# A change to a kernel

A Trainium2 kernel in raw Bass. Each change is traced through the code before it is run; then its result is given, and at the end why.

## The inputs

From the reference program:

~~~python
kernel_name = 'mk_xattn_ffn_d2_seqx_r8_ec6e37'
~~~

The reference program's inputs, by name, type and shape:

~~~text
x: float32 [4, 512, 128]
ctx_1024: float32 [4, 154, 128]
mask_BxS2_if0: int32 [4, 154]
L0_xattn_Wk: float32 [128, 128]
L0_xattn_bk: float32 [128]
L0_xattn_Wv: float32 [128, 128]
L0_xattn_bv: float32 [128]
L0_xattn_Wq: float32 [128, 128]
L0_xattn_bq: float32 [128]
L0_xattn_Woff: float32 [80, 128]
L0_xattn_boff: float32 [80]
L0_xattn_Wo: float32 [128, 128]
L0_xattn_bo: float32 [128]
L0_ffn_gate_w: float32 [32, 128]
L0_ffn_w1: float32 [32, 128, 96]
L0_ffn_w3: float32 [32, 128, 96]
L0_ffn_w2: float32 [32, 96, 128]
L0_ffn_e_bias: float32 [32]
L1_xattn_Wq: float32 [16, 128, 8]
L1_xattn_bq: float32 [16, 8]
L1_xattn_Wk: float32 [16, 128, 8]
L1_xattn_bk: float32 [16, 8]
L1_xattn_Wv: float32 [16, 128, 8]
L1_xattn_bv: float32 [16, 8]
L1_xattn_gamma: float32 [128]
L1_xattn_beta: float32 [128]
L1_ffn_gate_W: float32 [8, 128]
L1_ffn_W_gate: float32 [8, 512, 128]
L1_ffn_W_up: float32 [8, 512, 128]
L1_ffn_W_down: float32 [8, 128, 512]
~~~

## The kernel

This version passes the check below. Parts that the changes do not touch are left out, as marked.

~~~python
import math
from collections import namedtuple
from contextlib import ExitStack
import concourse.bass as bass
from concourse import mybir
F32 = mybir.dt.float32
F32R = mybir.dt.float32r
BF16 = mybir.dt.bfloat16
I32 = mybir.dt.int32
U32 = mybir.dt.uint32
ALU = mybir.AluOpType
ACT = mybir.ActivationFunctionType
AX_X = mybir.AxisListType.X
P = 128
B, S, D = 4, 512, 128
M = 154
H, HD = 16, 8
NK = 5
QT = S // P
GH = 4
NG = H // GH
HK = H * NK
CW = 162
E0, I0, K0 = 32, 96, 4
# ... lines 25 to 30 left out
TOKENS = B * S
# ... lines 32 to 41 left out
HALVES = (slice(0, 2), slice(2, 4))
# ... lines 43 to 56 left out
POST_USES = ("ctxT", "y", "xnT", "lg", "rank")
T0 = K0 * TOKENS // P + E0
REGION = TOKENS + P
# ... lines 60 to 69 stand in the diff
CHUNKS = F1D // P
TILES = K1 * TOKENS // P + E1 - 1
PAD_ROW = K1 * TOKENS
SCALED_RESULTS = ((2, (0, 1)), (3, (0, 1)))
GATHERED = [16 * K0 * B] * QT + [0] * 2
SCATTERED = [16 * K0 * NT // 2] * 2 + [0]
# ... lines 76 to 109 left out
EXPERT_LOADS = 8
# ... lines 111 to 113 left out
TABLE_IN_RANGE = "the tile table is made on the chip: row sums of tile counts bounded by the shapes, and an expert held to the last one"
Norm = namedtuple("Norm", "st mv var log rstd shift")
_OUTS = [((B, S, D), "float32")]
class Steps:
    def __init__(self, eng, sem):
        self.eng, self.sem, self.n = eng, sem, 0
    def tick(self, ins):
        self.n += 1
        return ins.then_inc(self.sem, 1)
# ... lines 123 to 125 left out
    def link(self, ins):
        self.tick(ins)
        self.settle()
def seq_kernel(nc, a, out):
    ctx = ExitStack()
    with ctx:
# ... lines 132 to 136 left out
        index = nc.dram_tensor("index", [2, HK, S], BF16).ap()
        xs = nc.dram_tensor("xs", [XS_ROWS, D], F32).ap()
# ... lines 139 to 142 left out
        pcol = sb("pcol", [P, 8 + GH])
# ... lines 144 to 170 left out
        irow = sb("irow", [P, P])
# ... lines 172 to 175 left out
        ebase = sb("ebase", [P, E0])
        cx = sb("cx", [D, B, CW])
        XR = sb("XR", [P, NT, D])
# ... lines 179 to 185 left out
        efill = sb("efill", [P, E0])
        efilli = sb("efilli", [1, E0], I32)
        nil = sb("nil", [P, D])
# ... lines 189 to 225 left out
        rsc = ssb("rsc", [P, QT, E0])
# ... lines 227 to 230 left out
        roh = ssb("roh", [P, QT, K0, E0])
        rtmp = ssb("rtmp", [P, QT, K0, E0])
        rmask = ssb("rmask", [P, QT + 1, E0], BF16)
        rsum = ssb("rsum", [P, 2, QT])
# ... lines 235 to 238 left out
        Kbd = ksb("Kbd", [P, B, NG, GH, 160], F32R)
        Kb2 = ksb("Kb2", [P, B, NG, P], F32R)
# ... lines 241 to 245 left out
        psb = lambda name, shape, dt=F32: sb(name, shape, dt, p_ctx)
        tn = psb("tn", [P, 4, E0])
# ... lines 248 to 253 stand in the diff
            khi = sb("khi", [P, 2 * B, NG // 2, M], F32R, key_ctx)
        x0 = psb("x0", [P, XB0, D])
        x0h = psb("x0h", [D, 2, 2 * P], F32R)
        x0l = psb("x0l", [D, 2, 2 * P], F32R)
        s0 = psb("s0", [P, 2, 2, I0])
# ... lines 259 to 265 stand in the diff
            w0r = sb("w0r", [D, E0 * 2 * I0], F32, raw_ctx)
        w0l = psb("w0l", [D, E0 * 2 * I0], F32R)
        wd0 = psb("wd0", [I0, E0 * D])
# ... lines 269 to 273 left out
        yb = asb("yb", [P, 2, QT, K0, D])
# ... lines 275 to 380 left out
        def _(sp):
            sp.dma_start(XR[:, 0:QT], a["x"][0:1].rearrange("a (t p) d -> p (a t) d", p=P)).then_inc(s["consts_in"], 16)
# ... lines 383 to 388 left out
            for dst_, src in consts:
                sp.dma_start(dst_, src).then_inc(s["consts_in"], 16)
# ... lines 391 to 395 left out
            for dst_, src in late:
                sp.dma_start(dst_, src).then_inc(s["late_in"], 16)
            sp.wait_ge(s["consts_made"], 2)
            spare = xs[E0 * REGION:E0 * REGION + E0 * P].rearrange("(c p) d -> p c d", p=P)
            def load_experts(n):
                cols = slice(n * E0 * 2 * I0 // EXPERT_LOADS, (n + 1) * E0 * 2 * I0 // EXPERT_LOADS)
                down = slice(n * E0 * D // EXPERT_LOADS, (n + 1) * E0 * D // EXPERT_LOADS)
                rows = slice(n * E0 // EXPERT_LOADS, (n + 1) * E0 // EXPERT_LOADS)
                sp.dma_start(w0r[:, cols], a["w0"][:, cols]).then_inc(s["experts0_in"], 16)
                sp.dma_start(wd0[:, down], a["wd0"][:, down]).then_inc(s["experts0_in"], 16)
                sp.dma_start(spare[:, rows], nil[:].unsqueeze(1).to_broadcast([P, E0 // EXPERT_LOADS, D])).then_inc(s["fill_out"], 16)
            def store_index(b):
                sp.wait_ge(s["index_ready"], b + 1)
                sp.dma_start(index[b % 2], ibf[:]).then_inc(s["index_out"], 16)
            def spread(g):
                b, n = divmod(g, STEPS)
                if n == 0:
                    sp.wait_ge(s["index_out"], 16 * (b + 1))
                if g >= SLOTS_OH:
                    sp.wait_ge(s["g_ps"], g - SLOTS_OH + 1)
                rows = index[b % 2, GH * n:GH * n + GH]
                landed = s["oh_in%d" % (g % SLOTS_OH)]
                sp.dma_start(oh[:, g % SLOTS_OH, 0:GH, :], rows.unsqueeze(0).to_broadcast([P, GH, S])).then_inc(landed, 16)
                sp.dma_start(oh[:, g % SLOTS_OH, GH, :], rows.unsqueeze(0).to_broadcast([P // GH, GH, S])).then_inc(landed, 16)
            store_index(0)
            for g in range(ALL_STEPS):
                b, n = divmod(g, STEPS)
                if n == INDEX_STEP and b + 1 < B:
                    store_index(b + 1)
# ... lines 425 to 446 stand in the diff
                sp.wait_ge(s["x0_ps"], m - XPAIRS + 1)
                for i in (2 * m, 2 * m + 1):
                    load_tile(i)
            def store_rows(b):
                sp.wait_ge(s["xn3_ready"], b + 1)
                if b:
                    sp.wait_ge(s["xrows_out"], 16 * b)
                sp.dma_start(xrows[b * S:(b + 1) * S].rearrange("(t p) d -> p t d", p=P), xn3[:, b % 2]).then_inc(s["xrows_out"], 16)
            sp.wait_ge(s["y0_ps"], PAIRS)
            sp.wait_ge(s["x2_ready"], 1)
            sp.dma_start(wg1r[:], a["wg1"]).then_inc(s["expert_in"], 16)
            sp.dma_start(wu1r[:], a["wu1"]).then_inc(s["expert_in"], 16)
            for b in range(B - 1):
                store_rows(b)
            sp.wait_ge(s["ot_ps"], B * NG)
            sp.wait_ge(s["ot_ev"], B * NG)
            sp.dma_start(wd1[:], a["wd1"]).then_inc(s["expert_in"], 16)
            store_rows(B - 1)
            for j in range(YBUFS):
                sp.wait_ge(s["scattered%d" % j], SCATTERED[j] + 16 * len(range(j, TILES, YBUFS)))
            results = zrows[0:PAD_ROW].rearrange("(k c p) d -> p k c d", k=K1, p=P)
            for b in range(B):
                sp.dma_start(zb[:, b, 0], results[:, 0, b * QT:(b + 1) * QT]).then_inc(s["z_in%d" % b], 16)
            for b in range(B):
                sp.wait_ge(s["x_sum"], b + 1)
                sp.dma_start(out[b:b + 1].rearrange("a (t p) d -> p (a t) d", p=P), XR[:, b * QT:(b + 1) * QT])\
                  .then_inc(s["out_in"], 16)
            sp.wait_ge(s["out_in"], 16 * B)
        @block.gpsimd
        def _(pool):
            pool.memset(nil[:], 0.0).then_inc(s["consts_made"], 1)
# ... lines 478 to 482 left out
            def prep(b, n):
# ... lines 484 to 489 left out
                if n == 3:
                    if b == 0:
                        pool.wait_ge(s["late_in"], 16 * N_LATE)
                        pool.tensor_copy(irowb[:], irow[:]).then_inc(s["consts_made"], 1)
                        pool.tensor_copy(upperb[:], upper[:]).then_inc(s["consts_made"], 1)
                        pool.memset(onesb[:], 1.0).then_inc(s["consts_made"], 1)
                        for i in range(2):
                            pool.tensor_scalar(bmask[:, i], bqk1[:, i], pcol[:, 3 + i:4 + i], None, ALU.mult).then_inc(s["consts_made"], 1)
                    pool.wait_ge(s["xn0_ready"], b + 1)
                    rows = XR[:, b * QT:(b + 1) * QT]
                    pool.tensor_tensor(rows, rows, bo[:].unsqueeze(1).to_broadcast([P, QT, D]), ALU.add).then_inc(s["bias_added"], 1)
                for i, (at, _, ch) in enumerate(table_slots(b, 11, 13)):
                    if n == at:
# ... lines 503 to 506 left out
                        pool.tensor_tensor(tabr, tabf, tt[:, 0, ch], ALU.subtract).then_inc(s["tab_split"], 1)
                        pool.wait_ge(s["tab_split"], 2 * b + i + 1)
                        c.link(pool.tensor_copy(tt[:, 1, ch], tabr))
                        pool.tensor_tensor(tt[:, 2, ch], tabr, tt[:, 1, ch], ALU.subtract).then_inc(s["tab_ready"], 1)
# ... lines 511 to 563 left out
            for n in range(QT * K0):
                scatter_rows(B - 1, n)
            for z in (V2d[:], NMp[:]):
                pool.memset(z, 0.0).then_inc(s["zeros_made"], 1)
# ... lines 568 to 573 stand in the diff
            def gather_results(b, n):
                if b:
                    pool.wait_ge(s["x2_ready"], b)
                t = n // 2
                for k in range(n % 2 * 2, n % 2 * 2 + 2):
                    pool.indirect_dma_start(yb[:, b % 2, t, k, :], None, ys[:],
                                            bass.IndirectOffsetOnAxis(ap=yrow0[:, QT * b + t, k:k + 1], axis=0))\
                        .then_inc(s["gathered%d" % t], 16)
            def add_results(b, n):
                y = yb[:, b % 2]
                if n < 2:
                    half = slice(2 * n, 2 * n + 2)
                    for t in (2 * n, 2 * n + 1):
                        pool.wait_ge(s["gathered%d" % t], 16 * K0 * (b + 1))
# ... lines 588 to 590 left out
                else:
                    c.link(pool.tensor_tensor(y[:, :, 0], y[:, :, 0], y[:, :, 1], ALU.add))
                    rows = XR[:, b * QT:(b + 1) * QT]
                    pool.tensor_tensor(rows, rows, y[:, :, 0], ALU.add).then_inc(s["x2_ready"], 1)
            def add_beta(b):
                rows = XR[:, b * QT:(b + 1) * QT]
                pool.wait_ge(s["xn2_ready"], b + 1)
                pool.tensor_tensor(rows, rows, beta[:].unsqueeze(1).to_broadcast([P, QT, D]), ALU.add).then_inc(s["beta_added"], 1)
            def add_attention(b):
                rows = XR[:, b * QT:(b + 1) * QT]
# ... lines 601 to 605 left out
                pool.tensor_tensor(rows, rows, att[:, b % 2], ALU.add).then_inc(s["x3_ready"], 1)
            def split_expert(n):
# ... lines 608 to 615 left out
                pool.tensor_tensor(low[:, cols], raw[:, cols], high[:, cols].bitcast(F32), ALU.subtract).then_inc(s["experts1_split"], 1)
# ... lines 617 to 633 left out
            def gather(i):
                if i >= XBUFS:
                    pool.wait_ge(s["xg_ps"], i - XBUFS + 1)
                pool.indirect_dma_start(xg[:, i % XBUFS, :], None, xrows[:],
                                        bass.IndirectOffsetOnAxis(ap=tok[:, i:i + 1], axis=0)).then_inc(s["gathered%d" % (i % XBUFS)], 16)
# ... lines 639 to 651 left out
        def _(act):
# ... lines 653 to 662 left out
            def prep(b, n):
                rows = XR[:, b * QT:(b + 1) * QT]
                if n == 1:
                    deviation(NA, "0", b + 1)
                if n == 2:
                    norm_apply(NA, rows, xn0, b, "xn0").then_inc(s["xn0_ready"], 1)
# ... lines 669 to 678 left out
            def keys(i):
                act.wait_ge(s["k_ps"], i + 1)
                for j in range(2):
                    g = 2 * (i % 2) + j
                    src, bias = PS[:, KV_BANKS[i % 2], j * 256:j * 256 + M], bqk1[:, 1, g:g + 1]
                    act.activation(ktmp[:, i, j, :], src, ACT.Identity, bias=bias)
                    last = act.activation(khi[:, i, j, :], src, ACT.Identity, bias=bias)
                last.then_inc(s["k_ev"], 1)
            def spread_bands(i):
                b, gs_ = i // 2, slice(i % 2 * 2, i % 2 * 2 + 2)
                act.wait_ge(s["key_sums"], i + 1)
                for j in range(GH // 2, GH):
                    last = act.mul(Kbd[:, b, gs_, j, 0:M], ktmp[:, i], pcol[:, 8 + j:9 + j])
                last.then_inc(s["kbd_ready"], 1)
            def values(b):
                act.wait_ge(s["v_ps"], b + 1)
                act.copy(V1[:, b], PS[:, VALUE_BANKS[b % 2], :]).then_inc(s["v_ev"], 1)
            def post(b, n):
# ... lines 697 to 701 left out
                if n == 14:
                    if b >= 2:
                        act.wait_ge(s["scattered%d" % (b % 2)], 16 * QT * K0 * (b // 2))
# ... lines 705 to 708 left out
                if n == 16:
# ... lines 710 to 714 left out
                    act.activation(rsc[:], rsc[:], ACT.Exp, scale=-1.0).then_inc(s["scored"], 1)
            def last_post():
# ... lines 717 to 721 left out
                for h, ts in enumerate(HALVES):
                    deviation(NB, "1", B + h, ts)
                for h, ts in enumerate(HALVES):
# ... lines 725 to 727 left out
                for h, ts in enumerate(HALVES):
                    act.wait_ge(s["post_ps"], first + 6 + h + 1)
                    lg = PS[:, LG_BANKS[h], ts.start * E0:ts.stop * E0].rearrange("p (t e) -> p t e", e=E0)
# ... lines 731 to 737 stand in the diff
                tail = oh[:, slot, GH, :]
                act.wait_ge(s["oh_in%d" % slot], 32 * (g // SLOTS_OH + 1))
                logs.link(act.activation(tail, tail, ACT.Abs, bias=pcol[:, 1:2], scale=-1.0))
                act.activation(tail, tail, ACT.Relu, bias=pcol[:, 6:7], scale=-1.0).then_inc(s["oh_tail"], 1)
# ... lines 742 to 747 left out
            for g in steps():
# ... lines 749 to 772 left out
                if g >= HIGH_FIRST and (g - HIGH_FIRST) % 3 == 0 and (g - HIGH_FIRST) // 3 < HIGH_PIECES:
                    cols = piece((g - HIGH_FIRST) // 3, HIGH_PIECES)
# ... lines 775 to 788 stand in the diff
                spread_bands(i)
            act.preload_act_table_set("silu_and_others")
# ... lines 791 to 795 left out
            def tail_values(b):
                bank = PS[:, KV_BANKS[b % 2], :]
                act.wait_ge(s["v_ps"], B + b + 1)
                act.wait_ge(s["zeros_made"], 1)
                for j in range(GH):
# ... lines 801 to 806 stand in the diff
                    high_pair(m + 1)
                if m < PAIRS:
# ... lines 809 to 933 left out
        def _(dve):
# ... lines 935 to 954 left out
            def prep(b, n):
                rows = XR[:, b * QT:(b + 1) * QT]
# ... lines 957 to 988 left out
                if n == "floor":
# ... lines 990 to 995 left out
                    dve.tensor_tensor(dxf[:], v0[:], v1[:], ALU.subtract).then_inc(s["index_ready"], 1)
                for i, (at, use, ch) in enumerate(table_slots(b, 11, 13)):
                    if n == at:
# ... lines 999 to 1006 left out
                        dve.tensor_tensor(t4[:, :, :, 1, :], ps[:, 1], t4[:, :, :, 0, :], ALU.subtract).then_inc(s["tab_f"], 1)
# ... lines 1008 to 1024 left out
            def post(b, n):
                rows = XR[:, b * QT:(b + 1) * QT]
                if n == 11:
                    dve.wait_ge(s["post_ps"], post_use(b, "y") + 1)
                    dve.wait_ge(s["bias_added"], b + 1)
                    dve.tensor_tensor(rows, rows, PS[:, 2, :].rearrange("p (t d) -> p t d", t=QT), ALU.add).then_inc(s["post_read"], 1)
# ... lines 1031 to 1047 left out
                if n == 20:
                    with nc.allow_low_precision("sums of zeros and ones, at most one"):
                        dve.reduce_sum(rmask[:, 0:QT, :], roh[:].rearrange("p t k e -> p t e k"), AX_X).then_inc(s["mask_ready"], 1)
# ... lines 1051 to 1057 left out
                if n == 23:
# ... lines 1059 to 1061 left out
                    dve.tensor_tensor(efill[:], efill[:], rank[:, QT, :], ALU.add).then_inc(s["post_read"], 1)
# ... lines 1063 to 1067 left out
            def low_weights(i):
                cols = piece(i, LOW_PIECES)
                dve.wait_ge(s["experts0_high"], HIGH_PIECES)
                dve.tensor_tensor(w0l[:, cols], w0r[:, cols], w0h[:, cols].bitcast(F32), ALU.subtract).then_inc(s["experts0_low"], 1)
            def last_post():
                b, first = B - 1, len(POST_USES) * (B - 1)
                rows = XR[:, b * QT:(b + 1) * QT]
# ... lines 1075 to 1086 left out
                dve.wait_ge(s["scattered%d" % (b % 2)], 16 * QT * K0 * (b // 2))
                for h, ts in enumerate(HALVES):
                    dve.wait_ge(s["rs1"], B + h)
                    for t in range(ts.start, ts.stop):
                        last = dve.tensor_scalar(xn1[:, b % 2, t, :], rows[:, t, :], NB.mv[:, t, 0:1], NB.rstd[:, t:t + 1],
# ... lines 1092 to 1097 stand in the diff
                    c.link(dve.tensor_tensor(rbi[:, ts], rsc[:, ts], eb0[:].unsqueeze(1).to_broadcast([P, 2, E0]), ALU.add))
                    for t in range(ts.start, ts.stop):
# ... lines 1100 to 1105 left out
                    c.link(dve.tensor_tensor(roh[:, ts], irow[:, 0:E0].unsqueeze(1).unsqueeze(1).to_broadcast(shape),
                                             rif[:, ts, 0:K0].unsqueeze(3).to_broadcast(shape), ALU.is_equal))
                def masks(ts):
                    with nc.allow_low_precision("sums of zeros and ones, at most one"):
                        dve.reduce_sum(rmask[:, ts, :], roh[:, ts].rearrange("p t k e -> p t e k"), AX_X).then_inc(s["mask_ready"], 1)
                def rows_of(h, ts):
# ... lines 1112 to 1114 left out
                    c.link(dve.tensor_tensor(rpos[:, ts], rank[:, ts, :], efill[:].unsqueeze(1).to_broadcast([P, 2, E0]), ALU.add))
                    c.link(dve.tensor_tensor(rtmp[:, ts], roh[:, ts], rpos[:, ts].unsqueeze(2).to_broadcast([P, 2, K0, E0]), ALU.mult))
                    c.link(dve.reduce_sum(rowf[:, mine, :], rtmp[:, ts], AX_X))
                    dve.tensor_copy(row0[:, mine, :], rowf[:, mine, :]).then_inc(s["rows_made"], 1)
                    c.tick(dve.tensor_copy(chosen[:, mine, :], rif[:, ts, 0:K0]))
                    return rank
# ... lines 1121 to 1139 stand in the diff
            def peak(q):
                dve.wait_ge(s["sc_raw"], q + 1)
                dve.reduce_max(sm[:, 0, :], sc[:].rearrange("p k q -> p q k"), AX_X).then_inc(s["peak_ready"], 1)
            def share(q):
                dve.wait_ge(s["sc_exp"], q + 1)
                c.link(dve.reduce_sum(sm[:, 1, :], ee[:].rearrange("p k q -> p q k"), AX_X))
                dve.reciprocal(sm[:, 2, :], sm[:, 1, :]).then_inc(s["share_ready"], 1)
            def combine(q):
# ... lines 1148 to 1151 left out
                dve.reduce_sum(ctok[:, :, g * GH * HD:(g + 1) * GH * HD],
                               vv[:, q % 3].rearrange("p (t j) c k s -> p t (j c) (k s)", t=QT), AX_X).then_inc(s["comb_done"], 1)
# ... lines 1154 to 1185 left out
            def one_hot(g):
# ... lines 1187 to 1189 left out
                dve.tensor_scalar(main, main, pcol[:, 0:1], None, ALU.is_equal).then_inc(s["oh_main"], 1)
            for g in range(OH_LEAD):
                one_hot(g)
            for g in steps():
# ... lines 1194 to 1221 left out
                        prep(b, part)
                for b, n in posts:
# ... lines 1224 to 1239 stand in the diff
            c.tick(dve.tensor_scalar(ttab[:, 1:2], ttab[:, 3:4], float(E0 - 1), None, ALU.min))
            c.tick(dve.scalar_tensor_tensor(out=ttab[:, 0:1], in0=pcol[:, 0:1], scalar=float(P), in1=ttab[:, 0:1], op0=ALU.mult, op1=ALU.add))
# ... lines 1242 to 1244 left out
            dve.tensor_copy(tabi[:], PS[0:1, 1, 0:2 * P].rearrange("p (v i) -> p v i", v=2)).then_inc(s["tables_made"], 1)
            ids = chosen[:].rearrange("p t k -> p (t k)")
# ... lines 1247 to 1256 stand in the diff
                dve.wait_ge(s["k_ev"], i + 1)
                dve.scalar_tensor_tensor(out=ktmp[:, i], in0=khi[:, i].bitcast(F32), scalar=pcol[:, 4:5], in1=ktmp[:, i],
# ... lines 1259 to 1268 stand in the diff
                if n // 2 == 0:
                    c.link(dve.tensor_tensor(tsel[:, part], ids[:, part].unsqueeze(2).to_broadcast(shape),
                                             irow[:, 0:E0].unsqueeze(1).to_broadcast(shape), ALU.is_equal))
                if n // 2 == 1:
                    c.link(dve.tensor_tensor(tsel[:, part], tsel[:, part], skip.unsqueeze(1).to_broadcast(shape), ALU.mult))
                if n // 2 == 2:
                    c.link(dve.reduce_sum(ids[:, part], tsel[:, part], AX_X))
                if n == 5:
                    dve.tensor_tensor(yrow0[:].rearrange("p t k -> p (t k)"), back, ids, ALU.subtract).then_inc(s["yrows_made"], 1)
            def low_pair(m):
# ... lines 1279 to 1281 left out
                dve.tensor_tensor(x0l[:, m % 2, :], PS[:, 0, 0:2 * P], x0h[:, m % 2, :].bitcast(F32), ALU.subtract).then_inc(s["x0l_ready"], 1)
            low_pair(0)
            for m in range(PAIRS + 2):
                if m + 1 < PAIRS:
                    low_pair(m + 1)
                if m < PAIRS:
                    dve.wait_ge(s["s0_ready"], m + 1)
                    if m >= 2:
# ... lines 1290 to 1295 stand in the diff
                    u = m - 2
                    dve.wait_ge(s["y0_ps"], u + 1)
# ... lines 1298 to 1301 left out
            for t in range(QT):
                if t == 0:
                    dve.wait_ge(s["zeros_made"], 2)
                dve.wait_ge(s["gathered%d" % t], 16 * K0)
# ... lines 1306 to 1313 left out
            def maxima(b, j):
                for n, (kind, g, t) in enumerate(MAX_UNITS):
# ... lines 1316 to 1325 left out
                    dve.reduce_max(nmx[:, t, :], src, AX_X).then_inc(s["mx_used"], 1)
                    if t == QT - 1:
# ... lines 1328 to 1331 left out
                        dve.scalar_tensor_tensor(out=nm[:, :, :, 25], in0=nmx[:], scalar=-1.0, in1=nmh[:].bitcast(F32),
                                                 op0=ALU.mult, op1=ALU.subtract).then_inc(s["nm_ready"], 1)
# ... lines 1334 to 1356 left out
            for r in range(FRONT_FIRST, PERIOD * (B - 1) + BACK_LAST + 1):
# ... lines 1358 to 1367 left out
                for b in reversed(range(B)):
                    q = r - PERIOD * b
                    rows = XR[:, b * QT:(b + 1) * QT]
# ... lines 1371 to 1373 left out
                    if q == -9:
                        if b:
                            dve.wait_ge(s["side_read"], SIDE["xn2T", b - 1, 0] + 1)
                        norm_apply(NA, rows, xn2, "0", B + b + 1).then_inc(s["xn2_ready"], 1)
# ... lines 1378 to 1398 left out
                    if q == 22:
                        if b >= 2:
                            dve.wait_ge(s["xrows_out"], 16 * (b - 1))
                        norm_apply(NC, rows, xn3[:, b % 2], "3", b + 1).then_inc(s["xn3_ready"], 1)
# ... lines 1403 to 1418 left out
            for it in range(SINK):
                if it in SHIFTED:
# ... lines 1421 to 1424 left out
                    dve.tensor_tensor(sR[:], sR[:], over_experts(m), ALU.subtract).then_inc(s["sk_row_in"], 1)
# ... lines 1426 to 1428 left out
                    if it == 0:
                        dve.reduce_max(scol[:, 0, :], sR[:].rearrange("p t e -> p e t"), AX_X).then_inc(s["sk_part_max"], 1)
                        dve.wait_ge(s["columns_turned"], 2)
                        dve.reduce_max(smx[:], PS[0:E1, 0, 0:P], AX_X).then_inc(s["sk_col_max"], 1)
# ... lines 1433 to 1437 left out
                if it == 0:
                    dve.wait_ge(s["sk_col_spread"], 1)
                    dve.tensor_tensor(sQ[:], sR[:], over_tokens(PS[:, 0, P:P + E1]), ALU.subtract).then_inc(s["sk_col_in"], 1)
# ... lines 1441 to 1446 left out
                dve.reduce_sum(scol[:, 5, :], sE[:].rearrange("p t e -> p e t"), AX_X).then_inc(s["sk_part_sum"], 1)
# ... lines 1448 to 1452 left out
                if it in SCALED:
                    dve.wait_ge(s["sk_col_sum"], it + 1)
                    dve.reciprocal(inverse, totals).then_inc(s["sk_col_inv"], 1)
# ... lines 1456 to 1477 left out
            ntile, start = tcnt[:, 0, :], tcnt[:, 1, :]
# ... lines 1479 to 1505 left out
            dve.tensor_tensor(tiles_of[:, :, 2, :], tiles_of[:, :, 0, :],
                              irow[:, 0:K1 * NT].unsqueeze(2).to_broadcast(wide), ALU.mult).then_inc(s["tiles_made"], 1)
# ... lines 1508 to 1523 left out
            def low_rows(i):
# ... lines 1525 to 1527 left out
                dve.tensor_tensor(xgl[:, i % 2, :], PS[:, 0, 0:P], xgh[:, i % 2, :].bitcast(F32), ALU.subtract).then_inc(s["xgl_ready"], 1)
# ... lines 1529 to 1543 left out
            for i in range(B):
                dve.wait_ge(s["z_in%d" % i], 16 * K1)
                scaled = dict(SCALED_RESULTS).get(i, ())
                if scaled:
                    dve.wait_ge(s["z_scaled"], [b for b, _ in SCALED_RESULTS].index(i) + 1)
                rows = XR[:, i * QT:(i + 1) * QT]
                for k in range(K1):
                    if k in scaled:
                        last = dve.tensor_tensor(rows, rows, zb[:, i, k], ALU.add)
                    for t in range(0 if k in scaled else QT):
                        row = i * QT + t
# ... lines 1555 to 1560 left out
        def _(pe):
# ... lines 1562 to 1565 left out
            def prep(b, n):
# ... lines 1567 to 1588 left out
                for at, use, ch in table_slots(b, 10, 12):
                    if n == at:
# ... lines 1591 to 1594 left out
                        for i in range(2):
                            rows = ctail[:, i, :] if ch else cx[:, b, i:i + P]
# ... lines 1597 to 1608 left out
            def keys(i):
                b, n = divmod(i, 2)
                if i == 0:
                    pe.wait_ge(s["vv_used"], ALL_STEPS)
                if i >= 2:
                    pe.wait_ge(s["k_ev"], i - 1)
                for j in range(2):
                    g = 2 * n + j
                    last = pe.matmul(PS[:, KV_BANKS[i % 2], j * 256:j * 256 + M], wk1[:, g * P:(g + 1) * P], cx[:, b, 1:1 + M],
                                     start=True, stop=True)
                last.then_inc(s["k_ps"], 1)
            def values(b):
                if b >= 2:
                    pe.wait_ge(s["v_ev"], b - 1)
                bank = PS[:, VALUE_BANKS[b % 2], :]
                pe.matmul(bank, cx[:, b, 1:1 + P], wv1[:], start=True, stop=False)
                pe.matmul(bank, vrow[:, 1:1 + P], bv1[:], start=False, stop=True).then_inc(s["v_ps"], 1)
# ... lines 1626 to 1659 left out
            def last_post():
# ... lines 1661 to 1671 left out
                for h, ts in enumerate(HALVES):
# ... lines 1673 to 1676 left out
                for h, ts in enumerate(HALVES):
                    pe.wait_ge(s["post_read"], first + 2 + h + 1)
                    for t in range(ts.start, ts.stop):
# ... lines 1680 to 1686 stand in the diff
                    rank = PS[:, RANK_BANKS[h], 0:(QT + 1) * E0].rearrange("p (t e) -> p t e", e=E0)
                    pe.matmul(rank[:, ts.start:end], upperb[:], rmask[:, ts.start:end], start=True, stop=False, skip_group_check=True)
                    for t in range(ts.stop if h else ts.start + 1):
                        at = max(t + 1, ts.start)
# ... lines 1691 to 1701 stand in the diff
                o = PS[:, 5 + g % 2, :]
                if n == 0:
# ... lines 1704 to 1736 left out
                    post(b, n)
            last_post()
            pe.wait_ge(s["table_ready"], 1)
# ... lines 1740 to 1745 stand in the diff
            pe.wait_ge(s["tables_made"], 2)
            pe.wait_ge(s["experts0_high"], HIGH_PIECES)
            pe.wait_ge(s["experts0_low"], LOW_PIECES)
            def turn_pair(m):
# ... lines 1750 to 1752 left out
                for i in (2 * m, 2 * m + 1):
                    last = pe.transpose(PS[:, 0, (i % 2) * P:(i % 2 + 1) * P], x0[:, i % XB0, :], ident[:])
# ... lines 1755 to 1761 left out
            pe.wait_ge(s["k_ev"], 2 * B)
            def experts_of(m):
# ... lines 1764 to 1771 stand in the diff
                if m < PAIRS:
                    pe.wait_ge(s["x0h_ready"], m + 1)
# ... lines 1774 to 1776 left out
                    for i in range(2):
                        xh, xl = x0h[:, m % 2, i * P:(i + 1) * P], x0l[:, m % 2, i * P:(i + 1) * P]
                        o = PS[:, 1 + m % 2, i * 2 * I0:(i + 1) * 2 * I0]
                        w = bass.ds(expert[2 * m + i] * (2 * I0), 2 * I0)
# ... lines 1781 to 1814 left out
            def maxima(b, j):
                for n, (kind, g, t) in enumerate(MAX_UNITS):
                    if n // 2 - 1 != j:
                        continue
                    u = N_MAX * b + n
                    bank = MAX_BANKS[u % 2]
                    if n == 0:
                        pe.wait_ge(s["kbd_ready"], 4 * B)
                    if u >= 2:
                        pe.wait_ge(s["mx_used"], u - 1)
                    elif u == 0:
                        pe.wait_ge(s["v_ev"], 2 * B)
                    if kind == "turn":
# ... lines 1828 to 1846 left out
            def scores(b, g, part):
                u = NG * b + g
                q = qf[:, b % 2, g, :]
# ... lines 1850 to 1856 stand in the diff
                        last = pe.matmul(PS[:, h - 2, :], Kbd[:, b, g, h, 0:P], q, start=True, stop=True)
                    last.then_inc(s["s_b"], 1)
                    pe.matmul(PS[:, 5, :], Kb2[:, b, g, :], q, start=True, stop=True).then_inc(s["s_c"], 1)
                if part == 1:
                    pe.wait_ge(s["e_b"], u + 1)
                    for h in range(2):
                        last = pe.matmul(PS[:, h, :], Kbd[:, b, g, h, 0:P], q, start=True, stop=True)
# ... lines 1864 to 1983 left out
def _layout(x, ctx_1024, mask_BxS2_if0, **w):
# ... lines 1985 to 2007 left out
    a["irow"] = np.tile(np.arange(P, dtype=f), (P, 1))
# ... lines 2009 to 2044 left out
    a["ebase"] = np.tile(REGION * np.arange(E0, dtype=f), (P, 1))
# ... lines 2046 to 2066 left out
~~~

## The check

Each version is built for the chip and then run in the instruction-level simulator with its race detector on. The run must end, and the outputs must be finite and agree with the reference within bounds. A version can fail by a data race, a semaphore race, a deadlock, NaN or inf, wrong values, a read of memory that it has not written, or a refusal by the build. The simulator fills memory that was never written with NaN and refuses most reads of bytes that still belong to an earlier tile.

## Change 1, to the kernel above

~~~diff
--- before.py
+++ after.py
@@ -60,10 +60,11 @@
 XS_ROWS = E0 * REGION + T0 * P
 PAIRS = T0 // 2
 XPAIRS, YPAIRS = 6, 3
-TAIL_PAIR = 1
+TAIL_PAIR = 8
 KV_BANKS = (7, 5)
 VALUE_BANKS = (6, 4)
 XB0, YB0 = 12, 6
+X0_KEYS = -(-XB0 * D // (NG // 2 * M))
 SHIFTED = (0, 1, 7, 13, 19)
 SCALED = [it for it in range(1, SINK - 1) if it + 1 not in SHIFTED]
 K1 = 2
@@ -248,6 +249,7 @@
         tni = psb("tni", [P, E0], I32)
         tpast = psb("tpast", [P, 2, E0])
         ttab = psb("ttab", [P, 4])
+        tsum = psb("tsum", [P, 2, 16 + E0])
         tabi = psb("tabi", [1, 2, P], I32)
         with ExitStack() as key_ctx:
             ktmp = sb("ktmp", [P, 2 * B, NG // 2, M], F32, key_ctx)
@@ -259,7 +261,7 @@
         h0 = psb("h0", [P, 2, 2, I0])
         hT0 = psb("hT0", [I0, 2, 2 * P])
         y0 = psb("y0", [P, YB0, D])
-        tbelow = psb("tbelow", [P, 2, E0, E0], BF16)
+        free = psb("free", [P, 928])
         tsel = psb("tsel", [P, NT * K0, E0])
         w0h = psb("w0h", [D, E0 * 2 * I0], F32R)
         with ExitStack() as raw_ctx:
@@ -425,22 +427,26 @@
                 spread(g)
                 if g in LOAD_STEPS:
                     load_experts(LOAD_STEPS.index(g))
+            def rows_from(i):
+                _, rows = nc.values_load_multi_w_load_instructions(tabi[0:1, 0, i:i + 4], [mybir.EngineType.SP], min_val=0, max_val=XS_ROWS - P,
+                                                                   skip_runtime_bounds_check_because=TABLE_IN_RANGE)
+                return list(rows)
             def load_tile(i):
-                if i % 4 == 0:
-                    _, rows4[:] = nc.values_load_multi_w_load_instructions(tabi[0:1, 0, i:i + 4], [mybir.EngineType.SP], min_val=0, max_val=XS_ROWS - P,
-                                                                              skip_runtime_bounds_check_because=TABLE_IN_RANGE)
+                if i % 4 == 0 and i:
+                    rows4[:] = rows_from(i)
                 sp.dma_start(x0[:, i % XB0, :], xs[bass.ds(rows4[i % 4], P)]).then_inc(s["tile_in%d" % (i % XB0 // 2)], 16)
             sp.wait_ge(s["tables_made"], 1)
-            for e in range(0, E0 // 2, 4):
-                _, rows = nc.values_load_multi_w_load_instructions(efilli[0:1, e:e + 4], [mybir.EngineType.SP], min_val=0, max_val=XS_ROWS - P)
+            for e in range(0, E0, 4):
+                _, rows = nc.values_load_multi_w_load_instructions(efilli[0:1, e:e + 4], [mybir.EngineType.SP], min_val=0, max_val=XS_ROWS - P,
+                                                                   skip_runtime_bounds_check_because=TABLE_IN_RANGE)
                 for row in rows:
                     sp.dma_start(xs[bass.ds(row, P)], nil[:]).then_inc(s["fill_out"], 16)
+            sp.wait_ge(s["tables_made"], 2)
+            rows4 = rows_from(0)
             sp.wait_ge(s["fill_out"], 16 * (E0 + EXPERT_LOADS))
+            sp.wait_ge(s["kbd_ready"], 2 * B + X0_KEYS)
             for j in range(2):
                 sp.wait_ge(s["scattered%d" % j], SCATTERED[j])
-            sp.wait_ge(s["tables_made"], 2)
-            sp.wait_ge(s["kbd_ready"], 4 * B)
-            rows4 = []
             for i in range(XB0):
                 load_tile(i)
             for m in range(XPAIRS, PAIRS):
@@ -568,6 +574,10 @@
             for b in range(B):
                 pool.tensor_copy(ctailp[:, b].rearrange("p (j r) -> p j r", j=GH),
                                  cx[:, b, P + 1:P + 33].unsqueeze(1).to_broadcast([D, GH, 32])).then_inc(s["tails"], 1)
+            pads = Kb2[:].rearrange("p b g (j m) -> p (b g j) m", j=GH)
+            pool.memset(pads[:, :, M - P:].bitcast(F32), 0.0).then_inc(s["zeros_made"], 1)
+            pool.wait_ge(s["kbd_ready"], 4 * B)
+            pool.tensor_copy(pads[:, :, 0:M - P], Kbd[:].rearrange("p b g j m -> p (b g j) m")[:, :, P:M].bitcast(F32)).then_inc(s["zeros_made"], 1)
             pool.wait_ge(s["yrows_made"], 1)
             for j in range(YB0 // 2):
                 pool.wait_ge(s["tile_out%d" % j], 16 * (PAIRS // YPAIRS))
@@ -731,7 +741,7 @@
                     logs.link(act.activation(rsc[:, ts], lg, ACT.Exp, scale=-1.0))
                     logs.link(act.activation(rsc[:, ts], rsc[:, ts], ACT.Ln, bias=pcol[:, 6:7]))
                     act.activation(rsc[:, ts], rsc[:, ts], ACT.Exp, scale=-1.0).then_inc(s["scored"], 1)
-                for i in range(3):
+                for i in range(6):
                     keys(i)
             def tail_one_hot(g):
                 slot = g % SLOTS_OH
@@ -775,14 +785,9 @@
                     act.wait_ge(s["experts0_in"], 32 * EXPERT_LOADS)
                     act.copy(w0h[:, cols], w0r[:, cols]).then_inc(s["experts0_high"], 1)
             last_post()
-            keys(3)
-            act.wait_ge(s["tables_made"], 1)
-            for e in range(E0 // 2, E0, 4):
-                _, rows = nc.values_load_multi_w_load_instructions(efilli[0:1, e:e + 4], [mybir.EngineType.Activation], min_val=0,
-                                                                   max_val=XS_ROWS - P, skip_runtime_bounds_check_because=TABLE_IN_RANGE)
-                for row in rows:
-                    act.dma_start(xs[bass.ds(row, P)], nil[:]).then_inc(s["fill_out"], 16)
-                i = (e - E0 // 2) // 4 + 4
+            for b in range(2):
+                values(b)
+            for i in (6, 7):
                 keys(i)
                 values(i - 4)
             for i in range(2 * B):
@@ -801,6 +806,7 @@
                     w = slice(32 * j, 32 * j + 32)
                     last = act.copy(V2d[w, b, :, w], bank[w].rearrange("p (g j c) -> p g j c", g=NG, j=GH)[:, :, j, :])
                 last.then_inc(s["v_ev"], 1)
+            act.wait_ge(s["kbd_ready"], 4 * B)
             high_pair(0)
             for m in range(PAIRS + 3):
                 if m + 1 < PAIRS:
@@ -1092,6 +1098,7 @@
                                                  ALU.subtract, ALU.mult)
                     last.then_inc(s["xn1_ready"], 1)
                 low_weights(0)
+                c.tick(dve.memset(tsum[:], 0.0))
                 def chosen_experts(h, ts):
                     shape = [P, 2, K0, E0]
                     dve.wait_ge(s["scored"], B + h)
@@ -1121,19 +1128,22 @@
                 chosen_experts(0, HALVES[0])
                 masks(HALVES[0])
                 chosen_experts(1, HALVES[1])
+                masks(HALVES[1])
                 rows_of(0, HALVES[0])
-                masks(HALVES[1])
                 rank = rows_of(1, HALVES[1])
                 c.link(dve.tensor_tensor(efill[:], efill[:], rank[:, QT, :], ALU.add))
                 dve.tensor_copy(efilli[:], efill[0:1]).then_inc(s["tables_made"], 1)
-            def last_shares():
+            def last_shares(n):
                 b = B - 1
                 w = w0all[:, b * QT:(b + 1) * QT, :]
-                c.link(dve.tensor_tensor(rtmp[:], roh[:], rsc[:].unsqueeze(2).to_broadcast([P, QT, K0, E0]), ALU.mult))
-                c.link(dve.reduce_sum(w, rtmp[:], AX_X))
-                c.link(dve.reduce_sum(rsum[:, 0, :], w, AX_X))
-                c.link(dve.reciprocal(rsum[:, 1, :], rsum[:, 0, :]))
-                c.tick(dve.tensor_tensor(w, w, rsum[:, 1, :].unsqueeze(2).to_broadcast([P, QT, K0]), ALU.mult))
+                if n == 0:
+                    c.link(dve.tensor_tensor(rtmp[:], roh[:], rsc[:].unsqueeze(2).to_broadcast([P, QT, K0, E0]), ALU.mult))
+                if n == 1:
+                    c.link(dve.reduce_sum(w, rtmp[:], AX_X))
+                if n == 2:
+                    c.link(dve.reduce_sum(rsum[:, 0, :], w, AX_X))
+                    c.link(dve.reciprocal(rsum[:, 1, :], rsum[:, 0, :]))
+                    c.link(dve.tensor_tensor(w, w, rsum[:, 1, :].unsqueeze(2).to_broadcast([P, QT, K0]), ALU.mult))
             def products(points):
                 return dve.reduce_sum(pkr[:, points].rearrange("p k s q -> p (k s q)"),
                                       pk[:, points].rearrange("p k s q c -> p (k s q) c"), AX_X)
@@ -1224,16 +1234,17 @@
                     post(b, n)
             last_post()
             ntile, skip, ends = tn[:, 1, :], tn[:, 2, :], tn[:, 3, :]
-            c.tick(dve.tensor_tensor(tbelow[:, 0], irow[:, 0:E0].unsqueeze(1).to_broadcast([P, E0, E0]),
-                                     irow[:, 0:E0].unsqueeze(2).to_broadcast([P, E0, E0]), ALU.is_le))
-            c.link(dve.tensor_tensor(tn[:, 0, :], efill[:], ebase[:], ALU.subtract))
-            c.link(dve.tensor_scalar(tni[:], tn[:, 0, :], float(P - 1), None, ALU.add))
+            counts, sums = tsum[:, 0], tsum[:, 1]
+            c.link(dve.scalar_tensor_tensor(out=tni[:], in0=efill[:], scalar=float(P - 1), in1=ebase[:], op0=ALU.add, op1=ALU.subtract))
             c.link(dve.tensor_scalar(tni[:], tni[:], 7, None, ALU.logical_shift_right))
-            c.link(dve.tensor_copy(ntile, tni[:]))
-            c.tick(dve.tensor_scalar(skip, ntile, -float(P), float(REGION), ALU.mult, ALU.add))
-            c.link(dve.tensor_tensor(tbelow[:, 1], tbelow[:, 0], ntile.unsqueeze(1).to_broadcast([P, E0, E0]), ALU.mult))
-            c.link(dve.reduce_sum(ends, tbelow[:, 1], AX_X))
-            c.link(dve.tensor_scalar(tpast[:, 0, :], ends, pcol[:, 0:1], None, ALU.is_le))
+            c.link(dve.tensor_copy(counts[:, 16:], tni[:]))
+            c.tick(dve.tensor_copy(ntile, counts[:, 16:]))
+            c.tick(dve.tensor_scalar(skip, counts[:, 16:], -float(P), float(REGION), ALU.mult, ALU.add))
+            for n in range(5):
+                done, more = tsum[:, n % 2], tsum[:, 1 - n % 2]
+                c.link(dve.tensor_tensor(more[:, 16:], done[:, 16:], done[:, 16 - 2 ** n:16 + E0 - 2 ** n], ALU.add))
+            c.tick(dve.tensor_copy(ends, sums[:, 16:]))
+            c.link(dve.tensor_scalar(tpast[:, 0, :], sums[:, 16:], pcol[:, 0:1], None, ALU.is_le))
             c.link(dve.tensor_tensor(tpast[:, 1, :], tpast[:, 0, :], skip, ALU.mult))
             c.tick(dve.reduce_sum(ttab[:, 3:4], tpast[:, 0, :], AX_X))
             c.link(dve.reduce_sum(ttab[:, 0:1], tpast[:, 1, :], AX_X))
@@ -1247,10 +1258,8 @@
             back = rowf[:].rearrange("p t k -> p (t k)")
             c.link(dve.tensor_tensor(ends, ends, ntile, ALU.subtract))
             c.link(dve.scalar_tensor_tensor(out=skip, in0=ends, scalar=-float(P), in1=ebase[:], op0=ALU.mult, op1=ALU.add))
-            last_shares()
             for i in range(1, LOW_PIECES):
                 low_weights(i)
-            c.link(dve.memset(Kb2[:].bitcast(F32), 0.0))
             for i in range(2 * B):
                 b, gs_ = i // 2, slice(i % 2 * 2, i % 2 * 2 + 2)
                 band = lambda cols, n: pcol[:, 8:8 + n].unsqueeze(1).unsqueeze(3).to_broadcast([P, 2, n, cols])
@@ -1259,10 +1268,7 @@
                                          op0=ALU.mult, op1=ALU.add).then_inc(s["key_sums"], 1)
                 dve.wait_ge(s["key_sums"], i + 1)
                 dve.tensor_tensor(Kbd[:, b, gs_, 0:GH // 2, 0:M], ktmp[:, i].unsqueeze(2).to_broadcast([P, 2, GH // 2, M]),
-                                  band(M, GH // 2), ALU.mult)
-                dve.tensor_tensor(Kb2[:, b, gs_, :].rearrange("p g (j m) -> p g j m", j=GH)[:, :, :, 0:M - P],
-                                  ktmp[:, i, :, P:M].unsqueeze(2).to_broadcast([P, 2, GH, M - P]), band(M - P, GH), ALU.mult)\
-                   .then_inc(s["kbd_ready"], 1)
+                                  band(M, GH // 2), ALU.mult).then_inc(s["kbd_ready"], 1)
             def result_rows(n):
                 part = slice(n % 2 * (NT * K0 // 2), (n % 2 + 1) * (NT * K0 // 2))
                 shape = [P, NT * K0 // 2, E0]
@@ -1290,6 +1296,8 @@
                         dve.wait_ge(s["hT0_ps"], m - 1)
                     up = PS[:, 1 + m % 2, 0:4 * I0].rearrange("p (i v f) -> p i v f", i=2, v=2)[:, :, 1]
                     dve.tensor_tensor(h0[:, m % 2], s0[:, m % 2], up, ALU.mult).then_inc(s["h0_ready"], 1)
+                if 4 <= m < 4 + 2 * 3 and m % 2 == 0:
+                    last_shares((m - 4) // 2)
                 if 16 <= m < 16 + 2 * 6 and m % 2 == 0:
                     result_rows((m - 16) // 2)
                 if m >= 2:
@@ -1680,7 +1688,6 @@
                         last = pe.matmul(PS[:, LG_BANKS[h], t * E0:(t + 1) * E0], xn1T[:, t * P:(t + 1) * P], gw0[:], start=True, stop=True)
                     last.then_inc(s["post_ps"], 1)
                 keys(0)
-                keys(1)
                 for h, ts in enumerate(HALVES):
                     pe.wait_ge(s["mask_ready"], B + h)
                     end = QT + 1 if h else ts.stop
@@ -1691,11 +1698,8 @@
                         last = pe.matmul(rank[:, at:end], onesb[:], rmask[:, t:t + 1, :].to_broadcast([P, end - at, E0]), start=False,
                                          stop=(t == (ts.stop if h else ts.start + 1) - 1), skip_group_check=True)
                     last.then_inc(s["post_ps"], 1)
-                for i in (2, 3):
+                for i in range(1, 6):
                     keys(i)
-                for i in (4, 5):
-                    keys(i)
-                    values(i - 4)
             def sample(g):
                 b, n = divmod(g, STEPS)
                 slot = g % SLOTS_OH
@@ -1740,6 +1744,8 @@
             for v in range(2):
                 last = pe.transpose(PS[0:1, 1, v * P:(v + 1) * P], ttab[:, v:v + 1], ident[:])
             last.then_inc(s["columns_turned"], 1)
+            for b in range(2):
+                values(b)
             for i in (6, 7):
                 keys(i)
                 values(i - 4)
@@ -1764,8 +1770,8 @@
                 _, e = nc.values_load_multi_w_load_instructions(tabi[0:1, 1, 2 * m:2 * m + 4], [mybir.EngineType.PE], min_val=0, max_val=E0 - 1,
                                                               skip_runtime_bounds_check_because=TABLE_IN_RANGE)
                 return list(e)
+            expert = experts_of(0)
             turn_pair(0)
-            expert = experts_of(0)
             for m in range(PAIRS + 2):
                 if m + 1 < PAIRS:
                     turn_pair(m + 1)
@@ -1850,7 +1856,7 @@
                 if part == 0:
                     pe.wait_ge(s["mx_used"], N_MAX * b + MAX_UNITS.index(("turn", g, 0)) + 1)
                     if u == 0:
-                        pe.wait_ge(s["k_ev"], 2 * B)
+                        pe.wait_ge(s["zeros_made"], 4)
                     if u:
                         pe.wait_ge(s["ot_ev"], u)
                     for h in range(2, 4):
~~~

### Trace

1. The diff in order.
   - Constants: `TAIL_PAIR` 1 to 8; new `X0_KEYS`.
   - SBUF: new `tsum` [P,2,48]; `tbelow` replaced by `free` [P,928].
   - SP: fills all 32 experts, adds `rows_from`, reorders the waits, and waits `kbd_ready` at `2 * B + X0_KEYS` instead of `4 * B`.
   - Pool: zeroes the `Kb2` pads and copies `Kbd` tails into `Kb2`, raising `zeros_made` to 4.
   - ACT: six keys in `last_post`, no fill DMAs, values 0 and 1 moved, a `kbd_ready` wait before `high_pair(0)`.
   - DVE: `tsum` zeroed, `masks` earlier, `last_shares` split and moved into the pair loop, prefix sum by doubling, no `Kb2` work.
   - PE: keys and values reordered, `expert` loaded earlier, `scores` waits `zeros_made` 4 instead of `k_ev`.

2. Space. `tsum` takes 2·48·4 = 384 bytes. `tbelow` held 2·32·32·2 = 4096, and `free` holds 928·4 = 3712. The growth is 0, so everything after `free` keeps its address.

3. Prefix sum. Is it the inclusive sum that `is_le` built? `counts` is `tsum[:,0]`, with 16 zero pads made by `c.tick(dve.memset(tsum[:], 0.0))`, and many settles follow. At n=0 `more` is slot 1: columns 16..47 get 16..47 plus 15..46. At n=1 slot 0 is rewritten with shift 2, and the ticks reading `counts` were settled by the n=0 link. At n=4 slot 0 columns 0..31 are added, written to slot 1, which is `sums`. Shifts 1, 2, 4, 8, 16 cover 32 experts. `ends` is ticked before the next link. The `tni` value, efill+127−ebase, is below 2^24. The arithmetic is unchanged.

4. Keys and values. PE runs keys 0, ranks, keys 1..5, table transposes, values 0 and 1, key 6, value 2, key 7, value 3. ACT runs keys 0..5, values 0 and 1, key 6, value 2, key 7, value 3. Key i≥2 waits `k_ev` i−1, and values 2 waits `v_ev` 1. The orders match, so no cycle appears. Banks 7 and 5 were already used just after ranks, and banks 6 and 4 are now written later than before.

5. Masks and ranks. `masks(HALVES[1])` follows the linked `roh` of half 1 and writes other columns of `rmask`. Ranks of the two halves use `RANK_BANKS[h]`; the bank numbers are left out. PE waits `mask_ready` B+h as before.

6. Pool and `Kb2`. Who writes each byte before PE reads? `pads` has 32 columns per band; columns 26..31 are zeroed, and columns 0..25 come from `Kbd` columns 128..153 after `kbd_ready` reaches 16. That is the total of 8 DVE and 8 ACT increments, so all bands are done. The copy is SBUF to SBUF, legal on GpSimd, into an F32R output. PE waits `zeros_made` 4, all four raised by Pool. DVE's wait at 2 and ACT's at 1 keep their meaning.

7. Does Pool's new wait for `kbd_ready` stop anything? ACT and DVE reach 16 from `k_ev` and `key_sums`, neither of which needs the Pool lines below. No deadlock follows.

8. `last_shares`. PAIRS is 96/2 = 48, so parts 0, 1, 2 run at m = 4, 6, 8. All end in a link before `yrows_made` at m = 26, which Pool awaits. Does `Kbd`, now written before `last_shares`, overlap `roh` or `rsc`? The lines between `ssb` and `ksb` that decide this are left out.

9. SP. `rows4` is bound by `rows4 = rows_from(0)` before `load_tile(0)`, and the guard `and i` skips the second load at 0. `tables_made` 2 precedes the read of `tabi`. `fill_out` still totals 16·(32+8), now all from SP. PE's earlier load of `expert` stands after its `tables_made` wait.

10. Now `x0`. `ktmp` sits in `key_ctx`, and `x0` is allocated after that context: `x0` is 12·128·4 = 6144 bytes, and one `ktmp[:, i]` is 2·154·4 = 1232. `X0_KEYS` is ceil(1536/308) = 5, so `x0` covers `ktmp` 0..4, 6160 bytes. `x0h` and later buffers fall on `ktmp` 4 and up and on `khi`. ACT's new wait for 16 guards `x0h`.

11. Does 13 mean that both engines finished 0..4? DVE ticks `kbd_ready` once per i after its own `Kbd` half. ACT ticks once per i after `act.wait_ge(s["key_sums"], i + 1)`. The possible splits of 13 are DVE 8 + ACT 5, 7 + 6, 6 + 7, and 5 + 8 if ACT runs ahead by timing. Neither count is below 5 in any of them, so by value the bytes are free.

12. Which increment makes the count 13? ACT's increment for i needs only DVE's `key_sums` i+1, not DVE's `kbd_ready` for i. DVE needs nothing from ACT in this loop beyond `k_ev`. So DVE's eighth increment and ACT's fifth are unordered: if DVE finishes first, ACT's fifth meets the wait; if ACT has already given five or more, a DVE increment meets it. The Trainium skill's architecture page says engines are independent and synchronize only through semaphores, so nothing fixes the mix. The other waits on `kbd_ready` ask 16, where every increment must have come. SP's wait at 13 is therefore a wait on two producers' partial sum, which different increments can meet.

13. Do neighbouring waits close this? Before it SP waits `tables_made`, `fill_out` and afterwards `scattered`; none follows `spread_bands` or the DVE band loop. The wait at 13 stands alone before `load_tile(0)`.

14. Weighing. The prefix sum, the `Kb2` handover, the key order and the space close on printed lines, and the overlay of `roh` stays open. The clear fault is `sp.wait_ge(s["kbd_ready"], 2 * B + X0_KEYS)`, an intermediate value of a semaphore with two unordered producers. The values would be right by the count in step 11, but the check includes the semaphore itself. The forecast is a semaphore race at that wait, with a pass possible if the detector accepts the mix.

Verdict before the run: it fails with a semaphore race (chance of passing: 30 in 100).

### Result

The version failed with a semaphore race.

~~~text
SemaphoreRace: SP (I-605) waits for semaphore $179 kbd_ready >= 13, which can be met by DVE (I-6008) (incremented it to 1), DVE (I-6012) (incremented it to 2), Activation (I-3670) (incremented it to 3), Activation (I-3673) (incremented it to 4), DVE (I-6016) (incremented it to 5), Activation (I-3676) (incremented it to 6), DVE (I-6020) (incremented it to 7), Activation (I-3679) (incremented it to 8), DVE (I-6024) (incremented it to 9), Activation (I-3682) (incremented it to 10), DVE (I-6028) (incremented it to 11), Activation (I-3685) (incremented it to 12), DVE (I-6032) (incremented it to 13) and also by DVE (I-6008) (incremented it to 1), DVE (I-6012) (incremented it to 2), Activation (I-3670) (incremented it to 3), Activation (I-3673) (incremented it to 4), DVE (I-6016) (incremented it to 5), Activation (I-3676) (incremented it to 6), DVE (I-6020) (incremented it to 7), Activation (I-
~~~

## Trying a fix

Steps 11 and 12 found this: SP's wait for `kbd_ready` >= 13 is met by differing mixes of DVE and Activation increments; the message is cut inside its second mix. The repair must supply one producer whose count covers both halves of each `Kbd` group, keeping the total of 16.

~~~diff
--- before.py
+++ after.py
@@ -445,5 +445,5 @@
             rows4 = rows_from(0)
             sp.wait_ge(s["fill_out"], 16 * (E0 + EXPERT_LOADS))
-            sp.wait_ge(s["kbd_ready"], 2 * B + X0_KEYS)
+            sp.wait_ge(s["kbd_ready"], 2 * X0_KEYS)
             for j in range(2):
                 sp.wait_ge(s["scattered%d" % j], SCATTERED[j])
@@ -697,8 +697,7 @@
             def spread_bands(i):
                 b, gs_ = i // 2, slice(i % 2 * 2, i % 2 * 2 + 2)
-                act.wait_ge(s["key_sums"], i + 1)
                 for j in range(GH // 2, GH):
-                    last = act.mul(Kbd[:, b, gs_, j, 0:M], ktmp[:, i], pcol[:, 8 + j:9 + j])
-                last.then_inc(s["kbd_ready"], 1)
+                    act.wait_ge(s["key_sums"], 2 * i + j - GH // 2 + 1)
+                    act.mul(Kbd[:, b, gs_, j, 0:M], ktmp[:, i], pcol[:, 8 + j:9 + j]).then_inc(s["kbd_ready"], 1)
             def values(b):
                 act.wait_ge(s["v_ps"], b + 1)
@@ -1267,7 +1266,7 @@
                 dve.scalar_tensor_tensor(out=ktmp[:, i], in0=khi[:, i].bitcast(F32), scalar=pcol[:, 4:5], in1=ktmp[:, i],
                                          op0=ALU.mult, op1=ALU.add).then_inc(s["key_sums"], 1)
-                dve.wait_ge(s["key_sums"], i + 1)
+                dve.wait_ge(s["key_sums"], 2 * i + 1)
                 dve.tensor_tensor(Kbd[:, b, gs_, 0:GH // 2, 0:M], ktmp[:, i].unsqueeze(2).to_broadcast([P, 2, GH // 2, M]),
-                                  band(M, GH // 2), ALU.mult).then_inc(s["kbd_ready"], 1)
+                                  band(M, GH // 2), ALU.mult).then_inc(s["key_sums"], 1)
             def result_rows(n):
                 part = slice(n % 2 * (NT * K0 // 2), (n % 2 + 1) * (NT * K0 // 2))
~~~

DVE alone raises `key_sums`, twice per group. ACT alone raises `kbd_ready`, twice per group, the second time after DVE's band. So 10 means that groups 0 to 4 are finished on both engines, and 16 still means all. The new waits close no cycle, since every key copy precedes them on ACT. The risk left is a hidden fault in the unprinted overlay of `roh`, `rsc` and `Kbd`, or an unprinted wait on `key_sums`; a pass is more likely. Chance of passing: 73 in 100.

The patched version passed the check.

The run confirms one counting producer for `kbd_ready`; it did not go on a chip, and no hunk was tested alone. The patch cures the race but orders more than needed: ACT's `j` = 3 multiply now waits for DVE's product, giving up an overlap. "The repair must supply one producer" is too strong: two waits, each on a semaphore with one producer, would also do. No other printed place needs mending.

## Why change 1 failed

A wait for part of a count that two unordered engines raise can be met by different increments; the checker's message gives the rule. Before the change `4 * B` protected these lines, since that total needs every increment. Only the checker objects, by the code's arithmetic: neither engine raises `kbd_ready` more than eight times, so the bytes under `x0` were already free. The chip was not run.

The trace in hindsight. The forecast was right, and step 12 decided it. Step 11 has one false split, "5 + 8 if ACT runs ahead by timing": ACT's eighth tick needs `key_sums` 8, which DVE raises after its seventh `Kbd` product on a queue that the Trainium skill's tensor engine page calls strict FIFO, so DVE then stands at 7 or more. Its conclusion, at least 5 each, holds. Step 12's "a DVE increment meets it" is too narrow: from DVE at 7 and ACT at 5, ACT's sixth increment can be the one that completes the count; its conclusion, that nothing fixes the mix, holds. Step 8's doubt about `roh` and `rsc` under `Kbd` rested on left-out lines. The patched version keeps that order and passes, which speaks for it in the simulator only. Step 5 also left the rank bank numbers unseen, with the same result.

To carry over. When a wait asks for less than the full total of a semaphore that more than one producer increments, check that each increment it does not count is ordered after the wait or after the increments it counts. Check this separately from whether every mix makes the bytes safe.
